# A change to a kernel

A Trainium2 kernel in raw Bass. Each change is traced through the code before it is run; then its result is given, and at the end why.

## The inputs

From the reference program:

~~~python
kernel_name = 'mk_flamingo_gated_d1_seqx_r8_2be15c'
~~~

The reference program's inputs, by name, type and shape:

~~~text
x: float32 [8, 128, 128]
ctx_1024: float32 [8, 128, 128]
g_xattn: float32 [1]
g_ffn: float32 [1]
L0_xattn_Wq: float32 [128, 128]
L0_xattn_bq: float32 [128]
L0_xattn_Wkv: float32 [128, 256]
L0_xattn_bkv: float32 [256]
L0_xattn_Wout: float32 [128, 128]
L0_xattn_bout: float32 [128]
L0_ffn_Wg: float32 [8, 128]
L0_ffn_W1: float32 [8, 512, 128]
L0_ffn_b1: float32 [8, 512]
L0_ffn_Wo: float32 [128, 256]
L0_ffn_bo: float32 [128]
~~~

## The kernel

This version passes the check below. Parts that the changes do not touch are left out, as marked.

~~~python
import concourse.bass as bass
from concourse import mybir
from contextlib import ExitStack
def flamingo_gated_block(nc, x, ctx_in, g_xattn, g_ffn, Wq, bq, Wkv, bkv, Wout, bout, Wg, W1, b1, Wo, bo, out):
    fp32, fp32r, u32 = mybir.dt.float32, mybir.dt.float32r, mybir.dt.uint32
    ALU, ACT, AX = mybir.AluOpType, mybir.ActivationFunctionType, mybir.AxisListType
    T, P, D = x.shape
    NH = 16
    HD = D // NH
    NG = 4
    HG = NH // NG
    GP = P // NG
    SCALE = float(HD) ** -0.5
    NE, H2, _ = W1.shape
    NC = H2 // P
    HH = H2 // 2
    PH = HH // NC
    LN_EPS, TOP_EPS = 1e-5, 1e-9
    T0 = 2
    RB = 4
    PAIRS = NE // 2
    GL = NE - 1
    es = ExitStack()
    with es:
        def sb(name, shape, dt=fp32):
            return es.enter_context(nc.sbuf_tensor(name, shape, dt))
        def sem(name):
            return es.enter_context(nc.semaphore(name))
# ... lines 29 to 56 left out
        wgT = sb("wgT", [D, NE])
# ... lines 58 to 84 left out
        xn2T = sb("xn2T", [D, 2, P])
        x_hi = sb("x_hi", [D, T, P], fp32r)
        x_lo = sb("x_lo", [D, T, P], fp32r)
        lg = sb("lg", [P, T, NE])
        lmax = sb("lmax", [P, RB])
        lsub = sb("lsub", [P, RB, NE])
        pe8 = sb("pe8", [P, RB, NE])
# ... lines 92 to 106 left out
        w_hi = sb("w_hi", [D, NE, H2], fp32r)
        w_lo = sb("w_lo", [D, NE, H2], fp32r)
        sig = sb("sig", [P, 3, 2, HH])
        gl = sb("gl", [P, GL, HH])
        gacc = sb("gacc", [P, 2, HH])
        gsum = sb("gsum", [P, 2, HH])
        gb = sb("gb", [P, HH])
# ... lines 114 to 116 left out
        ps = es.enter_context(nc.psum_tensor("ps", [P, 8, 512], fp32))
        MXB, SCB, PVB, AB, WB, OB = 0, 2, 4, 5, 6, 7
# ... lines 119 to 125 left out
        (s_setup, s_AT, s_AP, s_MX, s_mT, s_SC, s_PV, s_OT, s_aT, s_OP, s_XT, s_RT, s_WT, s_FF, s_GT, s_WO) = [
            sem(n) for n in ("s_setup", "s_AT", "s_AP", "s_MX", "s_mT", "s_SC", "s_PV", "s_OT", "s_aT", "s_OP",
                             "s_XT", "s_RT", "s_WT", "s_FF", "s_GT", "s_WO")]
        (a_tanh, a_setup, a_xc, a_hi, a_exp, a_o, a_aT, a_xT, a_lg, a_re, a_wh, a_sum, a_sig, a_gT) = [
            sem(n) for n in ("a_tanh", "a_setup", "a_xc", "a_hi", "a_exp", "a_o", "a_aT", "a_xT", "a_lg", "a_re",
                             "a_wh", "a_sum", "a_sig", "a_gT")]
        (v_chain, v_masks, v_idle, v_wqk, v_bout, v_var, v_xres, v_xn, v_qk, v_v, v_lo, v_max, v_mm, v_at, v_x1, v_var2, v_xn2,
         v_x2, v_route, v_comb, v_b1, v_wo, v_wl, v_woT, v_ones, v_g, v_gs, v_y) = [
            sem(n) for n in ("v_chain", "v_masks", "v_idle", "v_wqk", "v_bout", "v_var", "v_xres", "v_xn", "v_qk", "v_v", "v_lo",
                             "v_max", "v_mm", "v_at", "v_x1", "v_var2", "v_xn2", "v_x2", "v_route", "v_comb",
                             "v_b1", "v_wo", "v_wl", "v_woT", "v_ones", "v_g", "v_gs", "v_y")]
        (p_zero, p_ident, p_const, p_iota, p_rstd, p_km, p_qh, p_ql, p_rstd2, p_wa, p_acc, p_res, p_x1) = [
            sem(n) for n in ("p_zero", "p_ident", "p_const", "p_iota", "p_rstd", "p_km", "p_qh", "p_ql", "p_rstd2", "p_wa",
                             "p_acc", "p_res", "p_x1")]
        block = es.enter_context(nc.Block())
        def bc(ap, n):
            return ap.unsqueeze(2).to_broadcast([ap.shape[0], ap.shape[1], n])
        def rep(ap, n):
            return ap.unsqueeze(1).to_broadcast([ap.shape[0], n, ap.shape[1]])
        def on(t):
            return 0 <= t < T
        BUSY = (5, 1, 3, 2, 1, 3, 5, 4, 3)
        EARLY = 7
        ROUTE = {EARLY + 1: (2, 3), EARLY + 2: (4, 5), EARLY + 3: (6,), EARLY + 4: (7,), EARLY + 5: (8,),
                 EARLY + 6: (9, 10), EARLY + 7: (11,)}
        ROUTE_STAGES = 12
        steps = range(-2, T + 2)
        @block.sync
        def _(sp):
            xt = x.rearrange("t p d -> p t d")
            w1t = W1.rearrange("e (p c) d -> p e (c d)", c=NC)
            sp.dma_start(xs[:, 0:T0], xt[:, 0:T0]).then_inc(d_x[0], 16)
            sp.dma_start(wq[:, :], Wq).then_inc(d_wq, 16)
            sp.dma_start(bvb[:, :], bkv.partition_broadcast(P)).then_inc(d_bv, 16)
# ... lines 160 to 162 left out
            sp.dma_start(cs[:, T0:T], ctx_in.rearrange("t p d -> p t d")[:, T0:T]).then_inc(d_c[1], 16)
            sp.dma_start(b1s[:, :, :], b1.rearrange("e (p c) -> p e c", c=NC)).then_inc(d_b1, 16)
            sp.dma_start(wout[:, :], Wout).then_inc(d_wout, 16)
            sp.dma_start(bob[:, :], bo.partition_broadcast(P)).then_inc(d_bo, 16)
# ... lines 167 to 176 left out
        def _(pool):
# ... lines 178 to 194 left out
            def biased_w1(e):
                pool.wait_ge(v_b1, e + 1)
                w = w1[:, e, :].rearrange("p (c d) -> p c d", c=NC)
                nc.gpsimd.tensor_tensor(w, w, bc(w1b[:, e, :], D), ALU.add).then_inc(p_wa, 1)
            def masked(t):
                hm = bc(head_mask[:, :], P)
# ... lines 201 to 205 left out
                nc.gpsimd.tensor_tensor(k_hi_m[:, t % 2], rep(qk_hi[:, t % 3, 1, :].bitcast(fp32), HG), hm,
                                        ALU.mult).then_inc(p_km, 1)
                if t >= 3:
                    pool.wait_ge(s_SC, NG * (t - 2))
                nc.gpsimd.tensor_tensor(q_hi_m[:, t % 3], rep(qk_hi[:, t % 3, 0, :].bitcast(fp32), HG), hm,
                                        ALU.mult).then_inc(p_qh, 1)
                pool.wait_ge(v_lo, t + 1)
                nc.gpsimd.tensor_tensor(q_lo_m[:, t % 3], rep(qk_lo[:, t % 3, 0, :].bitcast(fp32), HG), hm,
                                        ALU.mult).then_inc(p_ql, 1)
                if t == 0:
                    pool.wait_ge(v_var, 2)
                    nc.gpsimd.tensor_tensor(rstd[:, T0:T], var_eps[:, T0:T], half_pow[:, T0:T],
                                            ALU.pow).then_inc(p_rstd, 1)
            def bias_residual(b):
                t = RB * b
                pool.wait_ge(v_route, ROUTE_STAGES * (b + 1))
                if b:
                    pool.wait_ge(p_res, 2 * b)
                nc.gpsimd.tensor_tensor(bo_share[:, :, :], rep(bob_t[:, :], RB), bc(scomb[:, t:t + RB], D),
                                        ALU.mult).then_inc(p_res, 1)
                pool.wait_ge(p_res, 2 * b + 1)
                nc.gpsimd.tensor_tensor(x1[:, t:t + RB, :], x1[:, t:t + RB, :], bo_share[:, :, :],
                                        ALU.add).then_inc(p_res, 1)
            for i in steps:
                if on(i + 2):
# ... lines 231 to 233 left out
                if i == -1:
                    pool.wait_ge(v_bout, 1)
                    nc.gpsimd.tensor_tensor(x1[:, :, :], xs[:, :, :], rep(boutb[:, :], T), ALU.add).then_inc(p_x1, 1)
                if i == T:
                    bias_residual(0)
# ... lines 239 to 243 left out
            for t in range(T):
                if t == RB:
                    bias_residual(1)
                for e in range(1, NE - 2):
                    pool.wait_ge(v_g, NE * t + e + 1)
                    if e > 1:
                        pool.wait_ge(p_acc, (NE - 3) * t + e - 1)
                    nc.gpsimd.tensor_tensor(gacc[:, t % 2, :], gacc[:, t % 2, :], gl[:, e % GL, :],
                                            ALU.add).then_inc(p_acc, 1)
        @block.scalar
        def _(act):
            ct = ctx_in.rearrange("t p d -> p t d")
            act.dma_start(cs[:, 0:T0], ct[:, 0:T0]).then_inc(d_c[0], 16)
            act.dma_start(wkv[:, :], Wkv).then_inc(d_wkv, 16)
            act.dma_start(bqk[:, 0:1], bq.unsqueeze(1)).then_inc(d_bqk, 16)
            act.dma_start(bqk[:, 1:3], bkv.rearrange("(d two) -> d two", two=2)).then_inc(d_bqk, 16)
            act.wait_ge(d_g, 32)
            nc.scalar.activation(tanh_g[:, :], gates[:, :], ACT.Tanh).then_inc(a_tanh, 1)
            def row_sum(e, c):
                if c == 0:
                    act.wait_ge(d_w1[e // 2], 16)
                if e >= 1 or c >= 1:
                    act.wait_ge(a_sum, NC * e + c)
                nc.scalar.activation(w_copy[:, :], w1[:, e, D * c:D * (c + 1)], ACT.Copy,
                                     accum_out=wsum[:, e, c:c + 1]).then_inc(a_sum, 1)
            def exp(t, g):
                act.wait_ge(s_SC, NG * t + g + 1)
                if t >= 2:
                    act.wait_ge(s_PV, NG * (t - 2) + g + 1)
                nc.scalar.activation(probs[:, t % 2, g, :], ps[:, SCB + g % 2, :], ACT.Exp).then_inc(a_exp, 1)
            def logits_out(t):
                act.wait_ge(s_RT, t + 1)
                nc.scalar.copy(lg[:, t, :], ps[:, OB, 0:NE]).then_inc(a_lg, 1)
            def router_exp(b):
                act.wait_ge(v_route, ROUTE_STAGES * b + 2)
                nc.scalar.activation(pe8[:, :, :], lsub[:, :, :], ACT.Exp).then_inc(a_re, 1)
            def sigmoid(n):
                act.wait_ge(s_FF, n + 1)
                if n >= 3:
                    act.wait_ge(v_g, 2 * (n - 2))
                b = 2 * (n % 3)
                nc.scalar.activation(
                    sig[:, n % 3, :, :].rearrange("p e (c h) -> p e c h", c=NC),
                    ps[:, b:b + 2, :].rearrange("p e (c h) -> p e c h", c=NC)[:, :, :, PH:P],
                    ACT.Sigmoid).then_inc(a_sig, 1)
            def hidden_out(t):
                act.wait_ge(s_GT, t + 1)
                if t >= 2:
                    act.wait_ge(s_WO, t - 1)
                nc.scalar.copy(gT[:, t % 2, :, :], ps[:, 6, 0:2 * P]).then_inc(a_gT, 1)
            for i in steps:
                if on(i + 2):
                    t = i + 2
                    act.wait_ge(s_AT, t + 1)
                    if t >= 2:
                        act.wait_ge(s_AP, t - 1)
                    nc.scalar.copy(xcT[:, t % 2, :], ps[:, AB, 0:2 * P]).then_inc(a_xc, 1)
                if on(i - 1):
                    t = i - 1
                    act.wait_ge(s_PV, NG * (t + 1))
                    if t >= 2:
                        act.wait_ge(s_OT, t - 1)
                    nc.scalar.copy(o_sb[:, t % 2, :, :], ps[:, PVB, :]).then_inc(a_o, 1)
                if 3 <= i < T + 1:
                    logits_out(i - 3)
# ... lines 309 to 315 left out
                if on(i + 2):
                    t = i + 2
                    act.wait_ge(v_qk, t + 1)
                    if t >= 3:
                        act.wait_ge(s_SC, NG * (t - 2))
                        act.wait_ge(p_ql, t - 2)
                    nc.scalar.copy(qk_hi[:, t % 3, :, :], qk[:, t % 2, :, :]).then_inc(a_hi, 1)
                if i > -2 and on(i + 2):
                    row_sum(i + 2, 1)
                if on(i):
                    act.wait_ge(s_WT, i + 1)
                    nc.scalar.copy(w_hi[:, i, :], ps[:, WB, :]).then_inc(a_wh, 1)
                if i == T:
                    sigmoid(1)
                    sigmoid(2)
                if on(i - 1):
                    t = i - 1
                    act.wait_ge(s_aT, t + 1)
                    if t >= 2:
                        act.wait_ge(s_OP, t - 1)
                    nc.scalar.copy(attT[:, t % 2, :], ps[:, OB, 0:P]).then_inc(a_aT, 1)
                if on(i):
                    exp(i, 2)
# ... lines 339 to 346 left out
                if i == -2:
                    for c in range(NC):
                        row_sum(0, c)
                if i == T:
                    sigmoid(3)
                    sigmoid(4)
                if on(i - 2):
                    t = i - 2
                    act.wait_ge(s_XT, t + 1)
                    if t >= 2:
                        act.wait_ge(s_RT, t - 1)
                        act.wait_ge(v_x2, t - 1)
                    nc.scalar.copy(xn2T[:, t % 2, :], ps[:, OB, 0:P]).then_inc(a_xT, 1)
                if i >= T:
                    sigmoid(5 + i - T)
                    logits_out(i - 2)
                if i == T + 1:
                    hidden_out(0)
            for n in range(EARLY, T * PAIRS):
                sigmoid(n)
                if n % PAIRS == 2:
                    hidden_out(n // PAIRS - 1)
                if n == EARLY:
                    router_exp(1)
            hidden_out(T - 1)
        @block.vector
        def _(dve):
            chain = [0]
            def link(ins):
                chain[0] += 1
                ins.then_inc(v_chain, 1)
                dve.wait_ge(v_chain, chain[0])
            def statistics(n, tiles):
                dve.wait_ge(d_x[n], 16)
                for t in tiles:
                    last = nc.vector.bn_stats(stats[:, t, :], xs[:, t, :])
                link(last)
                for t in tiles:
                    last = nc.vector.bn_aggr(mv[:, t, :], stats[:, t, :])
                link(last)
                nc.vector.tensor_scalar(var_eps[:, tiles[0]:tiles[-1] + 1], mv[:, tiles[0]:tiles[-1] + 1, 1],
                                        LN_EPS, None, ALU.add).then_inc(v_var, 1)
            nc.vector.memset(idle[:, :], 0.0).then_inc(v_idle, 1)
            statistics(0, range(0, T0))
# ... lines 391 to 393 left out
            nc.vector.tensor_reduce(row_mask[:, :], ident[:, :].rearrange("p (g c) -> p c g", g=NG)[:, 0:HG, :],
                                    AX.X, ALU.add).then_inc(v_masks, 1)
            link(nc.vector.tensor_reduce(group_mask[:, :], ident[:, :].rearrange("p (g c) -> p g c", g=NG),
                                         AX.X, ALU.add))
            nc.vector.tensor_copy(ones_r[:, :, :], bc(group_mask[:, :], P)).then_inc(v_ones, 1)
            def bias_shares(e):
                dve.wait_ge(a_sum, NC * (e + 1))
                if e == 0:
                    dve.wait_ge(d_b1, 16)
                link(nc.vector.tensor_tensor(w1b[:, e, :], b1s[:, e, :], wsum[:, e, :], ALU.subtract))
                nc.vector.tensor_scalar(w1b[:, e, :], w1b[:, e, :], 1.0 / D, None, ALU.mult).then_inc(v_b1, 1)
            def normalized(t):
                if t in (0, T0):
                    dve.wait_ge(p_rstd, 1 + (t == T0))
                if t >= 3:
                    dve.wait_ge(s_AT, t - 2)
                nc.vector.tensor_scalar(xn[:, t % 3, :], xs[:, t, :], mv[:, t, 0:1], rstd[:, t:t + 1],
                                        ALU.subtract, ALU.mult).then_inc(v_xn, 1)
            def maxima(t, g):
                dve.wait_ge(s_MX, NG * t + g + 1)
                if g == 0 and t >= 2:
                    dve.wait_ge(s_mT, t - 1)
                if g == 0 and t == 0:
                    dve.wait_ge(p_const, 4)
                nc.vector.tensor_reduce(neg_max[:, t % 2, GP * g:GP * g + HG],
                                        ps[:, MXB + g % 2, :].rearrange("p (r j) -> p r j", r=HG),
                                        AX.X, ALU.max, negate=True).then_inc(v_max, 1)
            def route(b, stages):
                t0 = RB * b
                L = lg[:, t0:t0 + RB, :]
                for k in stages:
                    if k > 0:
                        dve.wait_ge(v_route, ROUTE_STAGES * b + k)
                    if k == 0:
                        dve.wait_ge(a_lg, t0 + RB)
                        last = nc.vector.tensor_reduce(lmax[:, :], L, AX.X, ALU.max)
                    elif k == 1:
                        last = nc.vector.tensor_tensor(lsub[:, :, :], L, bc(lmax[:, :], NE), ALU.subtract)
                    elif k == 2:
                        dve.wait_ge(a_re, b + 1)
                        last = nc.vector.tensor_reduce(psum8[:, :], pe8[:, :, :], AX.X, ALU.add)
                    elif k == 3:
                        last = nc.vector.reciprocal(prec8[:, :], psum8[:, :])
                    elif k == 4:
                        last = nc.vector.tensor_tensor(pr8[:, :, :], pe8[:, :, :], bc(prec8[:, :], NE), ALU.mult)
                    elif k == 5:
                        for n in range(RB):
                            last = nc.vector.max(top8[:, n, :], pr8[:, n, :])
                    elif k == 6:
                        for n in range(RB):
                            nc.vector.max_index(idx8[:, n, :], top8[:, n, :], pr8[:, n, :])
                        last = nc.vector.tensor_tensor(s2[:, :], top8[:, :, 0], top8[:, :, 1], ALU.add)
                    elif k == 7:
                        nc.vector.tensor_copy(idxf[:, :, :], idx8[:, :, 0:2])
                        last = nc.vector.tensor_scalar(s2[:, :], s2[:, :], TOP_EPS, None, ALU.add)
                    elif k == 8:
                        if b == 0:
                            dve.wait_ge(p_iota, NE)
                        for n in range(2):
                            nc.vector.tensor_tensor(eq8[:, n, :, :], rep(iota8[:, :], RB), bc(idxf[:, :, n], NE),
                                                    ALU.is_equal)
                        last = nc.vector.reciprocal(r2[:, :], s2[:, :])
                    elif k == 9:
                        last = nc.vector.tensor_tensor(w2[:, :, :], top8[:, :, 0:2], bc(r2[:, :], 2), ALU.mult)
                    elif k == 10:
                        nc.vector.tensor_tensor(scomb[:, t0:t0 + RB], w2[:, :, 0], w2[:, :, 1], ALU.add)
                        for n in range(2):
                            last = nc.vector.tensor_tensor(eq8[:, n, :, :], eq8[:, n, :, :], bc(w2[:, :, n], NE),
                                                           ALU.mult)
                    else:
                        last = nc.vector.tensor_tensor(comb[:, t0:t0 + RB, :], eq8[:, 0, :, :], eq8[:, 1, :, :],
                                                       ALU.add)
                    last.then_inc(v_route, 1)
            def gated(n):
                t = n // PAIRS
                if n in (0, RB * PAIRS):
                    dve.wait_ge(v_route, ROUTE_STAGES * (n // (RB * PAIRS) + 1))
                dve.wait_ge(a_sig, n + 1)
                for e in (2 * (n % PAIRS), 2 * (n % PAIRS) + 1):
                    if e == 0:
                        dst = gacc[:, t % 2, :]
                        if t >= 2:
                            dve.wait_ge(v_gs, t - 1)
                    else:
                        dst = gl[:, e % GL, :]
                        if t >= 1 and e < NE - 2:
                            dve.wait_ge(p_acc, (NE - 3) * (t - 1) + e)
                    h4 = ps[:, 2 * (n % 3) + e % 2, :].rearrange("p (c h) -> p c h", c=NC)
                    nc.vector.scalar_tensor_tensor(
                        dst.rearrange("p (c h) -> p c h", c=NC), h4[:, :, 0:PH], comb[:, t, e:e + 1],
                        sig[:, n % 3, e % 2, :].rearrange("p (c h) -> p c h", c=NC),
                        ALU.mult, ALU.mult).then_inc(v_g, 1)
            def experts_sum(t):
                dve.wait_ge(v_g, NE * (t + 1))
                link(nc.vector.tensor_tensor(gb[:, :], gl[:, (NE - 2) % GL, :], gl[:, (NE - 1) % GL, :], ALU.add))
                dve.wait_ge(p_acc, (NE - 3) * (t + 1))
                if t >= 2:
                    dve.wait_ge(s_GT, t - 1)
                nc.vector.tensor_tensor(gsum[:, t % 2, :], gb[:, :], gacc[:, t % 2, :], ALU.add).then_inc(v_gs, 1)
            def result(t):
                if t % RB == 0:
                    dve.wait_ge(p_res, 2 * (t // RB + 1))
                dve.wait_ge(s_WO, t + 1)
                if t >= 2:
                    dve.wait_ge(d_out[t % 2], 16 * (t // 2))
                nc.vector.tensor_tensor(y[:, t % 2, :], ps[:, 7, 0:D], x1[:, t, :], ALU.add).then_inc(v_y, 1)
            normalized(0)
            normalized(1)
            dve.wait_ge(d_wq, 16)
            nc.vector.tensor_scalar(wqk[:, 0, :], wq[:, :], SCALE, None, ALU.mult)
            dve.wait_ge(d_wkv, 16)
            kv = wkv[:, :].rearrange("p (d two) -> p two d", two=2)
            nc.vector.tensor_copy(wqk[:, 1, :], kv[:, 0, :])
            nc.vector.tensor_copy(wv[:, :], kv[:, 1, :]).then_inc(v_wqk, 1)
            dve.wait_ge(d_bqk, 32)
            link(nc.vector.tensor_scalar(bqk[:, 0:1], bqk[:, 0:1], SCALE, None, ALU.mult))
            for i in steps:
                if i == 1:
                    dve.wait_ge(s_setup, 1)
                    nc.vector.tensor_copy(woT[:, :, :], ps[:, OB, 0:2 * P].rearrange("p (k d) -> p k d", k=2))
                    nc.vector.tensor_copy(wgT[:, :], ps[:, OB, 2 * P:2 * P + NE]).then_inc(v_woT, 1)
                if on(i + 1):
                    maxima(i + 1, 0)
                    maxima(i + 1, 1)
                if on(i - 1):
                    t = i - 1
                    dve.wait_ge(s_OT, t + 1)
                    o = ps[:, OB, :].rearrange("p (h c) -> p h c", c=GP)
                    if t >= 2:
                        dve.wait_ge(s_aT, t - 1)
                    link(nc.vector.reciprocal(rden[:, :], o[:, :, HD]))
                    nc.vector.tensor_tensor(att[:, t % 2, :].rearrange("p (h c) -> p h c", c=HD), o[:, :, 0:HD],
                                            bc(rden[:, :], HD), ALU.mult).then_inc(v_at, 1)
                if i == T - 2:
                    route(0, range(0, 2))
                if i == T - 1:
                    route(0, range(2, 8))
                if i == T:
                    gated(0)
                    gated(1)
                if on(i + 2):
                    t = i + 2
                    dve.wait_ge(s_AP, t + 1)
                    nc.vector.tensor_tensor(qk[:, t % 2, :, :], ps[:, AB, 0:2 * P].rearrange("p (k d) -> p k d", k=2),
                                            bc(bqk[:, 0:2], P), ALU.add).then_inc(v_qk, 1)
                    if t == 0:
                        dve.wait_ge(d_bv, 16)
                        dve.wait_ge(p_const, 5)
                    if t >= 3:
                        dve.wait_ge(s_PV, NG * (t - 2))
                    nc.vector.tensor_tensor(v_pad[:, t % 3, :, 0:HD],
                                            ps[:, AB, 2 * P:3 * P].rearrange("p (h c) -> p h c", c=HD),
                                            bvb[:, :].rearrange("p (h c two) -> p h c two", c=HD, two=2)[:, :, :, 1],
                                            ALU.add).then_inc(v_v, 1)
                if on(i + 1):
                    maxima(i + 1, 2)
                if i == 0:
                    dve.wait_ge(d_wout, 16)
                    nc.vector.tensor_scalar(wout_t[:, :], wout[:, :], tanh_g[:, 0:1], None, ALU.mult)
                    dve.wait_ge(d_bo, 16)
                    nc.vector.tensor_scalar(bob_t[:, :], bob[:, :], tanh_g[:, 1:2], None, ALU.mult).then_inc(v_xres, 1)
                    dve.wait_ge(d_wo, 16)
                    nc.vector.tensor_scalar(wo_t[:, :].rearrange("d (c p) -> d c p", c=NC),
                                            wo[:, :].rearrange("d (p c) -> d c p", c=NC),
                                            tanh_g[:, 1:2], None, ALU.mult).then_inc(v_wo, 1)
                if on(i + 2):
                    t = i + 2
# ... lines 561 to 576 left out
                if on(i - 1):
                    t = i - 1
                    dve.wait_ge(s_OP, t + 1)
                    if t == 0:
                        dve.wait_ge(p_x1, 1)
                    ins = nc.vector.tensor_tensor(x1[:, t, :], ps[:, OB, 0:D], x1[:, t, :], ALU.add)
                    ins.then_inc(v_x1, 1)
                    dve.wait_ge(v_x1, t + 1)
                    link(nc.vector.bn_stats(stats2[:, t % 2, :], x1[:, t, :]))
                    link(nc.vector.bn_aggr(mv2[:, t % 2, :], stats2[:, t % 2, :]))
                    nc.vector.tensor_scalar(var2[:, t % 2:t % 2 + 1], mv2[:, t % 2, 1:2], LN_EPS, None,
                                            ALU.add).then_inc(v_var2, 1)
                if i == T - 1:
                    route(0, range(8, ROUTE_STAGES))
                if i == T:
                    gated(2)
                if on(i + 1):
                    t = i + 1
                    dve.wait_ge(s_mT, t + 1)
                    if t >= 2:
                        dve.wait_ge(s_SC, NG * (t - 1))
                    nc.vector.tensor_tensor(max_m[:, t % 2, :, :], rep(ps[:, WB, 0:P], HG), bc(row_mask[:, :], P),
                                            ALU.mult).then_inc(v_mm, 1)
                if i == -1:
                    normalized(2)
                    dve.wait_ge(a_tanh, 1)
                    dve.wait_ge(d_bout, 16)
                    nc.vector.tensor_scalar(boutb[:, :], boutb[:, :], tanh_g[:, 0:1], None,
                                            ALU.mult).then_inc(v_bout, 1)
                if on(i + 4) and i > -2:
                    normalized(i + 4)
                if on(i - 1):
                    t = i - 1
                    dve.wait_ge(p_rstd2, t + 1)
                    if t >= 2:
                        dve.wait_ge(s_XT, t - 1)
                    nc.vector.tensor_scalar(xn2[:, t % 2, :], x1[:, t, :], mv2[:, t % 2, 0:1],
                                            rstd2[:, t % 2:t % 2 + 1], ALU.subtract, ALU.mult).then_inc(v_xn2, 1)
                if i == T:
                    gated(3)
                if on(i - 2):
                    t = i - 2
                    dve.wait_ge(a_xT, t + 1)
                    link(nc.vector.tensor_scalar(x_hi[:, t, :], xn2T[:, t % 2, :], 1.0, None, ALU.add))
                    nc.vector.scalar_tensor_tensor(x_lo[:, t, :], xn2T[:, t % 2, :], 1.0,
                                                   x_hi[:, t, :].bitcast(fp32), ALU.add,
                                                   ALU.subtract).then_inc(v_x2, 1)
                if i == T:
                    gated(4)
                    experts_sum(0)
                    gated(5)
                if i == T + 1:
                    gated(6)
                    route(1, range(0, 2))
            for n in range(EARLY, T * PAIRS):
                gated(n)
                if n in ROUTE:
                    route(1, ROUTE[n])
# ... lines 635 to 641 left out
        def _(pe):
            mm = nc.tensor.matmul
            def max_scores(t, g):
                n = NG * t + g
                if g == 0:
                    pe.wait_ge(p_km, t + 1)
                    if t == 0:
                        pe.wait_ge(v_ones, 1)
                if n >= 2:
                    pe.wait_ge(v_max, n - 1)
                r = slice(GP * g, GP * (g + 1))
                mm(ps[:, MXB + g % 2, :], qk_hi[r, t % 3, 0, :], k_hi_m[r, t % 2, :, :], start=True,
                   stop=True).then_inc(s_MX, 1)
            def scores(t, g):
                n = NG * t + g
# ... lines 657 to 661 left out
                o = ps[:, SCB + g % 2, :]
                mm(o, qk_hi[r, t % 3, 1, :], q_hi_m[r, t % 3, :, :], start=True, stop=False)
                mm(o, qk_hi[r, t % 3, 1, :], q_lo_m[r, t % 3, :, :], start=False, stop=False)
                mm(o, qk_lo[r, t % 3, 1, :], q_hi_m[r, t % 3, :, :], start=False, stop=False)
                if g == 0:
                    pe.wait_ge(v_mm, t + 1)
                mm(o, ones_r[:, g, :], max_m[:, t % 2, :, :], start=False, stop=True).then_inc(s_SC, 1)
            def weighted(t, g):
                pe.wait_ge(a_exp, NG * t + g + 1)
                if g == 0 and t >= 1:
                    pe.wait_ge(a_o, t)
                for r in range(HG):
                    last = mm(ps[GP * r:GP * (r + 1), PVB, P * g:P * (g + 1)], v_pad[:, t % 3, HG * g + r, :],
                              probs[:, t % 2, g, P * r:P * (r + 1)], start=True, stop=True)
                last.then_inc(s_PV, 1)
            def logits(t):
                pe.wait_ge(a_xT, t + 1)
                mm(ps[:, OB, 0:NE], xn2T[:, t % 2, :], wgT[:, :], start=True, stop=True).then_inc(s_RT, 1)
            def experts(n):
                t, j = n // PAIRS, n % PAIRS
                if j == 0:
                    pe.wait_ge(v_x2, t + 1)
                if n == 0:
                    pe.wait_ge(v_max, NG * T)
                if n == 1:
                    pe.wait_ge(a_exp, NG * T)
                if n == 2:
                    pe.wait_ge(a_o, T)
                if n >= 3:
                    pe.wait_ge(v_g, 2 * (n - 2))
                if t == 0:
                    pe.wait_ge(v_wl, 2 * j + 2)
                for e in (2 * j, 2 * j + 1):
                    o = ps[:, 2 * (n % 3) + e % 2, :]
                    mm(o, x_hi[:, t, :], w_hi[:, e, :], start=True, stop=False)
                    mm(o, x_hi[:, t, :], w_lo[:, e, :], start=False, stop=False)
                    last = mm(o, x_lo[:, t, :], w_hi[:, e, :], start=False, stop=True)
                last.then_inc(s_FF, 1)
            def down(t):
                pe.wait_ge(a_gT, t + 1)
                if t == 0:
                    pe.wait_ge(a_lg, T)
                else:
                    pe.wait_ge(v_y, t)
                for k in range(2):
                    last = mm(ps[:, 7, 0:D], gT[:, t % 2, k, :], woT[:, k, :], start=(k == 0), stop=(k == 1))
                last.then_inc(s_WO, 1)
            def turn(t):
                pe.wait_ge(v_gs, t + 1)
                if t >= 1:
                    pe.wait_ge(a_gT, t)
                for k in range(2):
                    last = nc.tensor.transpose(ps[:, 6, P * k:P * (k + 1)], gsum[:, t % 2, P * k:P * (k + 1)],
                                               ident[:, :])
                last.then_inc(s_GT, 1)
            def keep_busy(n):
                for _ in range(n):
                    mm(ps[:, OB, :], idle[:, 0:P], idle[:, :], start=True, stop=True)
            pe.wait_ge(v_idle, 1)
            keep_busy(BUSY[0])
            pe.wait_ge(p_ident, 1)
            for i in steps:
# ... lines 724 to 747 left out
                if on(i - 1):
# ... lines 749 to 752 left out
                    if t >= 2:
                        pe.wait_ge(a_lg, t - 1)
                    for g in range(NG):
                        last = nc.tensor.transpose(ps[:, OB, P * g:P * (g + 1)], o_sb[:, t % 2, g, :], ident[:, :])
                    last.then_inc(s_OT, 1)
                if i == T:
                    experts(2)
# ... lines 760 to 762 left out
                if on(i + 2):
# ... lines 764 to 769 left out
                    mm(ps[:, AB, P:2 * P], wqk[:, 1, :], cT, start=True, stop=True)
                    mm(ps[:, AB, 2 * P:3 * P], cT, wv[:, :], start=True, stop=True).then_inc(s_AP, 1)
                    if t < 2:
                        keep_busy(BUSY[2 + 2 * t])
                if on(i + 1):
                    max_scores(i + 1, 2)
                if on(i):
                    pe.wait_ge(p_wa, i + 1)
                    pe.wait_ge(v_mm, i + 1)
                    for c in range(NC):
                        last = nc.tensor.transpose(ps[:, WB, P * c:P * (c + 1)],
                                                   w1[:, i, D * c:D * (c + 1)], ident[:, :])
                    last.then_inc(s_WT, 1)
                if on(i - 1):
                    t = i - 1
                    pe.wait_ge(v_at, t + 1)
                    nc.tensor.transpose(ps[:, OB, 0:P], att[:, t % 2, :], ident[:, :]).then_inc(s_aT, 1)
                if i == T:
                    experts(3)
# ... lines 789 to 795 left out
                if on(i - 1):
                    t = i - 1
                    pe.wait_ge(a_aT, t + 1)
                    if t == 0:
                        pe.wait_ge(v_xres, 1)
                    mm(ps[:, OB, 0:D], attT[:, t % 2, :], wout_t[:, :], start=True, stop=True).then_inc(s_OP, 1)
                if i == -1:
                    keep_busy(BUSY[7])
                if on(i):
                    scores(i, 3)
                    weighted(i, 2)
                if i == T - 1:
                    experts(0)
                if on(i - 2):
                    t = i - 2
                    if i == T:
                        experts(4)
                    if on(i - 1):
                        pe.wait_ge(v_x1, i)
                    if t >= 1:
                        pe.wait_ge(a_lg, t)
                    pe.wait_ge(v_xn2, t + 1)
                    nc.tensor.transpose(ps[:, OB, 0:P], xn2[:, t % 2, :], ident[:, :]).then_inc(s_XT, 1)
                if on(i + 1):
                    t = i + 1
                    pe.wait_ge(v_max, NG * (t + 1))
                    if t >= 1:
                        pe.wait_ge(v_wl, t)
                    nc.tensor.transpose(ps[:, WB, 0:P], neg_max[:, t % 2, :], ident[:, :]).then_inc(s_mT, 1)
                if i == -1:
                    keep_busy(BUSY[8])
                if i >= T:
                    experts(5 + i - T)
                    logits(i - 2)
                if i == T + 1:
                    turn(0)
                if i == 0:
                    pe.wait_ge(v_wo, 1)
                    for k in range(2):
                        nc.tensor.transpose(ps[:, OB, k * D:(k + 1) * D], wo_t[:, k * P:(k + 1) * P], ident[:, :])
                    pe.wait_ge(d_wg, 16)
                    nc.tensor.transpose(ps[:, OB, 2 * P:2 * P + NE], wg[:, :], ident[0:NE, 0:NE]).then_inc(s_setup, 1)
            for n in range(EARLY, T * PAIRS):
                experts(n)
                if n % PAIRS == 2:
                    turn(n // PAIRS - 1)
                if n % PAIRS == 3:
                    down(n // PAIRS - 1)
            turn(T - 1)
            down(T - 1)
_INS = ["x", "ctx_1024", "g_xattn", "g_ffn", "L0_xattn_Wq", "L0_xattn_bq", "L0_xattn_Wkv", "L0_xattn_bkv",
        "L0_xattn_Wout", "L0_xattn_bout", "L0_ffn_Wg", "L0_ffn_W1", "L0_ffn_b1", "L0_ffn_Wo", "L0_ffn_bo"]
def kernel(**inputs):
# ... lines 849 to 853 left out
    for name in _INS:
        a = np.ascontiguousarray(inputs[name])
        arrays[f"in_{name}"] = a
        args.append(nc.dram_tensor(f"in_{name}", a.shape, mybir.dt.from_np(a.dtype), kind="ExternalInput").ap())
    shape = inputs["x"].shape
    out = nc.dram_tensor("out", shape, mybir.dt.float32, kind="ExternalOutput").ap()
# ... lines 860 to 863 left out
~~~

## The check

Each version is built for the chip and then run in the instruction-level simulator with its race detector on. The run must end, and the outputs must be finite and agree with the reference within bounds. A version can fail by a data race, a semaphore race, a deadlock, NaN or inf, wrong values, a read of memory that it has not written, or a refusal by the build. The simulator fills memory that was never written with NaN and refuses most reads of bytes that still belong to an earlier tile.

## Change 1, to the kernel above

~~~diff
--- before.py
+++ after.py
@@ -144,7 +144,7 @@
             return ap.unsqueeze(1).to_broadcast([ap.shape[0], n, ap.shape[1]])
         def on(t):
             return 0 <= t < T
-        BUSY = (5, 1, 3, 2, 1, 3, 5, 4, 3)
+        BUSY = (9, 1, 3, 2, 1, 3, 5, 4, 3)
         EARLY = 7
         ROUTE = {EARLY + 1: (2, 3), EARLY + 2: (4, 5), EARLY + 3: (6,), EARLY + 4: (7,), EARLY + 5: (8,),
                  EARLY + 6: (9, 10), EARLY + 7: (11,)}
@@ -273,19 +273,20 @@
                 nc.scalar.activation(probs[:, t % 2, g, :], ps[:, SCB + g % 2, :], ACT.Exp).then_inc(a_exp, 1)
             def logits_out(t):
                 act.wait_ge(s_RT, t + 1)
-                nc.scalar.copy(lg[:, t, :], ps[:, OB, 0:NE]).then_inc(a_lg, 1)
+                nc.scalar.copy(lg[:, t, :], ps[:, OB, P:P + NE]).then_inc(a_lg, 1)
             def router_exp(b):
                 act.wait_ge(v_route, ROUTE_STAGES * b + 2)
-                nc.scalar.activation(pe8[:, :, :], lsub[:, :, :], ACT.Exp).then_inc(a_re, 1)
+                nc.scalar.activation(pe8[:, :, :], lsub[:, :, :], ACT.Sigmoid if b else ACT.Exp).then_inc(a_re, 1)
             def sigmoid(n):
-                act.wait_ge(s_FF, n + 1)
                 if n >= 3:
                     act.wait_ge(v_g, 2 * (n - 2))
-                b = 2 * (n % 3)
-                nc.scalar.activation(
-                    sig[:, n % 3, :, :].rearrange("p e (c h) -> p e c h", c=NC),
-                    ps[:, b:b + 2, :].rearrange("p e (c h) -> p e c h", c=NC)[:, :, :, PH:P],
-                    ACT.Sigmoid).then_inc(a_sig, 1)
+                for e in ((0, 2),) if n < T * PAIRS - 1 else ((0, 1), (1, 2)):
+                    act.wait_ge(s_FF, 2 * n + e[1])
+                    b = 2 * (n % 3)
+                    nc.scalar.activation(
+                        sig[:, n % 3, e[0]:e[1], :].rearrange("p e (c h) -> p e c h", c=NC),
+                        ps[:, b + e[0]:b + e[1], :].rearrange("p e (c h) -> p e c h", c=NC)[:, :, :, PH:P],
+                        ACT.Sigmoid).then_inc(a_sig, 1)
             def hidden_out(t):
                 act.wait_ge(s_GT, t + 1)
                 if t >= 2:
@@ -357,10 +358,12 @@
                         act.wait_ge(s_RT, t - 1)
                         act.wait_ge(v_x2, t - 1)
                     nc.scalar.copy(xn2T[:, t % 2, :], ps[:, OB, 0:P]).then_inc(a_xT, 1)
-                if i >= T:
-                    sigmoid(5 + i - T)
-                    logits_out(i - 2)
+                if i == T:
+                    sigmoid(5)
                 if i == T + 1:
+                    logits_out(T - 2)
+                    sigmoid(6)
+                    logits_out(T - 1)
                     hidden_out(0)
             for n in range(EARLY, T * PAIRS):
                 sigmoid(n)
@@ -431,6 +434,10 @@
                         last = nc.vector.tensor_tensor(lsub[:, :, :], L, bc(lmax[:, :], NE), ALU.subtract)
                     elif k == 2:
                         dve.wait_ge(a_re, b + 1)
+                        if b:
+                            link(nc.vector.tensor_scalar(lsub[:, :, :], pe8[:, :, :], -1.0, 1.0, ALU.mult, ALU.add))
+                            link(nc.vector.reciprocal(lsub[:, :, :], lsub[:, :, :]))
+                            link(nc.vector.tensor_tensor(pe8[:, :, :], pe8[:, :, :], lsub[:, :, :], ALU.mult))
                         last = nc.vector.tensor_reduce(psum8[:, :], pe8[:, :, :], AX.X, ALU.add)
                     elif k == 3:
                         last = nc.vector.reciprocal(prec8[:, :], psum8[:, :])
@@ -470,6 +477,11 @@
                     dve.wait_ge(v_route, ROUTE_STAGES * (n // (RB * PAIRS) + 1))
                 dve.wait_ge(a_sig, n + 1)
                 for e in (2 * (n % PAIRS), 2 * (n % PAIRS) + 1):
+                    if n == T * PAIRS - 1 and e == NE - 1:
+                        dve.wait_ge(v_g, NE * T - 1)
+                        dve.wait_ge(p_acc, (NE - 3) * T)
+                        link(nc.vector.tensor_tensor(gb[:, :], gl[:, (NE - 2) % GL, :], gacc[:, t % 2, :], ALU.add))
+                        dve.wait_ge(a_sig, n + 2)
                     if e == 0:
                         dst = gacc[:, t % 2, :]
                         if t >= 2:
@@ -484,12 +496,15 @@
                         sig[:, n % 3, e % 2, :].rearrange("p (c h) -> p c h", c=NC),
                         ALU.mult, ALU.mult).then_inc(v_g, 1)
             def experts_sum(t):
+                rest = gl[:, (NE - 1) % GL, :]
                 dve.wait_ge(v_g, NE * (t + 1))
-                link(nc.vector.tensor_tensor(gb[:, :], gl[:, (NE - 2) % GL, :], gl[:, (NE - 1) % GL, :], ALU.add))
-                dve.wait_ge(p_acc, (NE - 3) * (t + 1))
+                if t < T - 1:
+                    link(nc.vector.tensor_tensor(gb[:, :], gl[:, (NE - 2) % GL, :], rest, ALU.add))
+                    dve.wait_ge(p_acc, (NE - 3) * (t + 1))
+                    rest = gacc[:, t % 2, :]
                 if t >= 2:
                     dve.wait_ge(s_GT, t - 1)
-                nc.vector.tensor_tensor(gsum[:, t % 2, :], gb[:, :], gacc[:, t % 2, :], ALU.add).then_inc(v_gs, 1)
+                nc.vector.tensor_tensor(gsum[:, t % 2, :], gb[:, :], rest, ALU.add).then_inc(v_gs, 1)
             def result(t):
                 if t % RB == 0:
                     dve.wait_ge(p_res, 2 * (t // RB + 1))
@@ -531,6 +546,7 @@
                 if i == T:
                     gated(0)
                     gated(1)
+                    gated(2)
                 if on(i + 2):
                     t = i + 2
                     dve.wait_ge(s_AP, t + 1)
@@ -588,8 +604,6 @@
                                             ALU.add).then_inc(v_var2, 1)
                 if i == T - 1:
                     route(0, range(8, ROUTE_STAGES))
-                if i == T:
-                    gated(2)
                 if on(i + 1):
                     t = i + 1
                     dve.wait_ge(s_mT, t + 1)
@@ -605,6 +619,8 @@
                                             ALU.mult).then_inc(v_bout, 1)
                 if on(i + 4) and i > -2:
                     normalized(i + 4)
+                if i == T:
+                    gated(3)
                 if on(i - 1):
                     t = i - 1
                     dve.wait_ge(p_rstd2, t + 1)
@@ -612,8 +628,6 @@
                         dve.wait_ge(s_XT, t - 1)
                     nc.vector.tensor_scalar(xn2[:, t % 2, :], x1[:, t, :], mv2[:, t % 2, 0:1],
                                             rstd2[:, t % 2:t % 2 + 1], ALU.subtract, ALU.mult).then_inc(v_xn2, 1)
-                if i == T:
-                    gated(3)
                 if on(i - 2):
                     t = i - 2
                     dve.wait_ge(a_xT, t + 1)
@@ -676,7 +690,9 @@
                 last.then_inc(s_PV, 1)
             def logits(t):
                 pe.wait_ge(a_xT, t + 1)
-                mm(ps[:, OB, 0:NE], xn2T[:, t % 2, :], wgT[:, :], start=True, stop=True).then_inc(s_RT, 1)
+                if t >= 1:
+                    pe.wait_ge(a_lg, t)
+                mm(ps[:, OB, P:P + NE], xn2T[:, t % 2, :], wgT[:, :], start=True, stop=True).then_inc(s_RT, 1)
             def experts(n):
                 t, j = n // PAIRS, n % PAIRS
                 if j == 0:
@@ -695,8 +711,7 @@
                     o = ps[:, 2 * (n % 3) + e % 2, :]
                     mm(o, x_hi[:, t, :], w_hi[:, e, :], start=True, stop=False)
                     mm(o, x_hi[:, t, :], w_lo[:, e, :], start=False, stop=False)
-                    last = mm(o, x_lo[:, t, :], w_hi[:, e, :], start=False, stop=True)
-                last.then_inc(s_FF, 1)
+                    mm(o, x_lo[:, t, :], w_hi[:, e, :], start=False, stop=True).then_inc(s_FF, 1)
             def down(t):
                 pe.wait_ge(a_gT, t + 1)
                 if t == 0:
@@ -813,7 +828,7 @@
                     if on(i - 1):
                         pe.wait_ge(v_x1, i)
                     if t >= 1:
-                        pe.wait_ge(a_lg, t)
+                        pe.wait_ge(a_xT, t)
                     pe.wait_ge(v_xn2, t + 1)
                     nc.tensor.transpose(ps[:, OB, 0:P], xn2[:, t % 2, :], ident[:, :]).then_inc(s_XT, 1)
                 if on(i + 1):
@@ -824,9 +839,12 @@
                     nc.tensor.transpose(ps[:, WB, 0:P], neg_max[:, t % 2, :], ident[:, :]).then_inc(s_mT, 1)
                 if i == -1:
                     keep_busy(BUSY[8])
-                if i >= T:
-                    experts(5 + i - T)
-                    logits(i - 2)
+                if i == T:
+                    experts(5)
+                if i == T + 1:
+                    logits(T - 2)
+                    experts(6)
+                    logits(T - 1)
                 if i == T + 1:
                     turn(0)
                 if i == 0:
~~~

### Trace

1. Hunks in order.
- `BUSY[0]` 5 to 9: more warm-up matmuls in bank OB=7.
- `logits_out`: reads bank 7 columns P:P+NE.
- `router_exp`: Sigmoid for b=1, writing `pe8`.
- `sigmoid`: waits `s_FF` at 2n+e[1]; n=T*PAIRS-1 becomes two instructions and two `a_sig` increments.
- ACT tail: `logits_out(T - 2)` moves to i=T+1.
- `route` k=2: three linked DVE operations on `lsub` and `pe8` when b=1.
- `gated`: last expert gets an early `gb` sum and an `a_sig` wait.
- `experts_sum`: a short form for t=T-1.
- `gated(2)` and `gated(3)` move earlier at i=T.
- `logits`: writes bank 7 columns P:P+NE, with an `a_lg` wait.
- `experts`: `s_FF` increments twice per n.
- XT transpose waits `a_xT` instead of `a_lg`.
- PE tail: `logits(T - 2)` moves to i=T+1, before `experts(6)`.

2. Constants. Two route batches of RB=4 cover the tiles, so T=8, PAIRS=4 and NE=8, hence T*PAIRS=32. From bank widths P=128 and H2=512, so NC=4. The warm-up writes happen before the first real OB value; nine instead of five identical writes on one queue alter nothing read later.

3. `s_FF` counts. `experts(0)` gives 2, `experts(15)` gives 32, `experts(31)` gives 63 then 64. `sigmoid(0)` waits 2, `sigmoid(15)` waits 32, and `sigmoid(31)` waits 63 for bank 2, then 64 for bank 3. All printed `s_FF` increments come from PE matmuls, which the Trainium skill's TensorE page says complete in program order. Thus 63 means exactly that bank 2 is finished. ACT reading bank 2 while PE writes bank 3 uses different banks. The size-one slice `ps[:, b + e[0]:b + e[1], :]` keeps four dimensions after the rearrange on both sides.

4. `a_sig` and the last pair. `gated(31)` waits 32, met by the first half, and handles e=6 into `gl[6]`. For e=7 it waits `v_g` at 63 (8*7+7=63), then `p_acc` at 40. Pool gives five increments a tile, 5*8=40, and its last needs `v_g` 62, so nothing circular arises. `gb` becomes `gl[6] + gacc[1]`, linked. Then `a_sig` 33 covers `sig[:, 1, 1]`. e=7 writes `gl[0]`, and `experts_sum(7)` waits `v_g` 64 and adds `gb` to `gl[0]`. All eight terms enter once. The removed `p_acc` wait for t=7 is made up by the one before `gb`. Could `gl[0]` still have a Pool reader? Pool reads e=1..5, slots 1..5, so no.

5. Router batch 1. `lsub` is logits minus maximum, so at most 0, and s=sigmoid is at most 0.5. DVE forms 1-s, its reciprocal, and s/(1-s), which equals exp(lsub). At the maximum 0.5/0.5=1. The denominator is at least 0.5, so no inf. Overwriting `lsub` follows `dve.wait_ge(a_re, b + 1)`, which is ACT's completed read, and each step is linked. `ALU.mult, ALU.add` with immediates gives -s+1 as needed.

6. Moves of `gated(2)` and `gated(3)` at i=8. `gated(2)` needs `sigmoid(2)`, which ACT issues before the `attT` copy. `experts(2)` waits `a_o` 8 and is on PE before the att transpose. DVE has already issued `v_at` 8, so no circle. `gated(3)` needs `experts(3)`, placed before the OP matmul, with `v_g` 2 from `gated(0)`. ACT reaches `sigmoid(3)` after `attT`, whose `s_aT` 8 is available. DVE then does xn2(7), used by PE only at i=9. `experts(4)` waits `v_g` 4 and `experts(5)` waits 6, both supplied before they are needed. Four ACT lines blocks are left out, but no printed line closes a loop.

7. XT transpose without `a_lg`, steady state. At i=5, t=3: the wait was `a_lg` 3. Earlier in the same iteration PE runs `pe.wait_ge(a_lg, t - 1)` with t=4, also 3, before the OT transposes. At i=8 that wait gives 6, the same as the old one. The PE call for early logits is in unprinted lines, but it must stand ahead of that wait. Up to i=8 nothing is lost.

8. i=9. `on(i - 1)` is false. XT transpose(7) waits `a_xT` 7, so ACT has finished reading xn2T(6). `logits_out(5)` finished at i=8 and `logits(6)` has not been issued, so this transpose finds bank 7 free.

9. Next on PE at i=9 is `logits(T - 2)`, t=6. Its waits are `pe.wait_ge(a_xT, 7)` and `pe.wait_ge(a_lg, 6)`. Both are already met before the transpose. It writes bank 7 columns 128:136, all 128 partitions. Meanwhile ACT, released by `s_XT` 8, runs `nc.scalar.copy(xn2T[:, t % 2, :], ps[:, OB, 0:P])` with t=7, reading bank 7 columns 0:128. Does anything make `logits(6)` follow that copy? It would take `a_xT` 8, and that is awaited only by `logits(7)`, after `experts(6)`. Does anything make the copy follow `logits(6)`? The copy waits `s_RT` at t-1=6, which `logits(5)` meets; `logits(6)` gives 7. Neither direction is ordered.

10. The bytes are disjoint, so the values survive: the transpose data in columns 0:128 is not overwritten, and xn2T slot 0, read by `logits(6)`, is not slot 1 that the copy writes. However, the Trainium skill's PSUM page states that a TensorE write and a ScalarE read of one bank and quadrant at once are a collision even at disjoint columns, and that guarding must be by bank. The old code had the matching wait: `logits_out(6)` ended before transpose(7), and `logits(7)` waited for `a_xT` 8. The copy starts at the transpose's completion, just when the queued small matmul comes through, so overlap in time is likely.

11. Remaining places. `logits(7)` waits `a_xT` 8 and `a_lg` 7, so bank 7 is quiet. `route(1, ...)` waits `a_lg` 8, reached by ACT after `sigmoid(6)`, which needs `experts(6)` and `v_g` 8 from `gated(3)`. `gated(6)` precedes the route call on DVE and `sigmoid(6)` is available to it. `down(0)` waits `a_lg` 8 before writing bank 7. No deadlock shows.

12. Weighing. Counts, arithmetic and progress close. The one open fault is in step 9: PE write of `ps[:, OB, P:P + NE]` against ACT read of `ps[:, OB, 0:P]` in the same bank, unordered. A detector looking at bytes alone would let it by, and the values would be right; one looking at banks would report it. The forecast is a PSUM bank conflict, with real doubt over the detector's granularity.

Verdict before the run: it fails with a data race (chance of passing: 42 in 100).

### Result

The version failed with a data race.

~~~text
PsumBankConflict: PSUM bank conflict (core 0): Activation READ(ps) and the earlier PE WRITE(ps) both use PSUM bank 7, partitions 0-31, and nothing orders them: the earlier instruction is PE instruction #501 and engine Activation is only synchronized with PE instructions through #500.
Prior Instruction I-2242 :  PE Matmult wait:S[a_lg]>=6 out=[dt.float32@ps_set+3712:[[4096, 128], [1, 8]]] in=[dt.float32@wgT_set:[[8, 128], [1, 8]], dt.float32@xn2T_set:[[256, 128], [1, 128]]] start_tensor_calc=True stop_tensor_calc=True tile_size=(128, 128) tile_position=(0, 0)  update:S[s_RT]++1
Current Instruction I-651 : ACT TensorCopy wait:S[v_x2]>=6 out=[dt.float32@xn2T_set+128:[[256, 128], [1, 128]]] in=[dt.float32@ps_set+3584:[[4096, 128], [1, 128]]]  update:S[a_xT]++1
~~~

## Trying a fix

Step 9 found it. PE #501 is `logits(T - 2)`, waiting `a_lg` 6 and writing bank 7; I-651 is the `xn2T` copy for t=7, synchronized only through #500, the transpose. `logits(T - 2)` must wait for `a_xT` at T, because that copy's completion is the missing order.

~~~diff
--- before.py
+++ after.py
@@ -843,4 +843,5 @@
                     experts(5)
                 if i == T + 1:
+                    pe.wait_ge(a_xT, T)
                     logits(T - 2)
                     experts(6)
~~~

The eighth `a_xT` increment is the copy for t=7, so the write to columns P:P+NE now follows its read. The copy needs `s_XT` 8, `s_RT` 6 and `v_x2` 6, all supplied without `logits(T - 2)`, so the wait closes no circle. `logits(T - 1)` still waits `a_lg` 7. The remaining risk is a later fault hidden by this one, around the split last sigmoid or the rewritten router exponential; their counts close on paper. Chance of passing: 88 in 100.

The patched version passed the check.

The pass confirms that waiting for `a_xT` at `T` orders the two uses of bank 7 and opens no deadlock; the patched version was not run on a chip. The patch cures the fault. It gives up the overlap of `logits(T - 2)`, and of `experts(6)` queued behind it, with the last `xn2T` copy. An ACT wait for `s_RT` at `T - 1` before that copy would order the pair the other way, so the "must wait" of the try is too strong: either order would do (the other was not run).

## Why change 1 failed

The deciding rule, from the message and the Trainium skill's PSUM page, is that a TensorE write and a ScalarE read are kept apart by bank and quadrant, disjoint columns included. Before the change, `logits(6)` ran at `i` = 8 and transpose(7) waited for `a_lg` 7, so both were ordered before the copy. A run on a chip could go wrong when the accesses coincide: the page gives `PSUM_COLLISION` and wrong read data (not run).

The trace in hindsight. The forecast of the change was right, and step 9 decided it by showing that neither access awaits the other. Its "awaited only by `logits(7)`" holds for PE; DVE also waits for `a_xT` 8, which does not order the matmul. Step 10 is false at "The bytes are disjoint, so the values survive": the Trainium skill's PSUM page says that colliding readers mostly get wrong data, at disjoint columns too. Step 12 repeats this with "the values would be right"; that holds for byte contents, not for a colliding read on a chip. Step 8 is wrong at "ACT has finished reading xn2T(6)": that copy reads bank 7 and writes `xn2T`; its conclusion that the bank is free stands. The result settles the doubt about granularity: for two different engines in PSUM the check works by bank and partitions, not by bytes. The pass of the patched version bears out steps 4, 5 and 11 as far as the simulator goes. Step 7 leaned on an unprinted early `logits` call, and step 6 rested on left-out ACT lines, which it miscounted: the ACT program has two left-out runs (309 to 315 and 339 to 346), not four.

To carry over. When a PSUM result moves to other columns of a shared bank and its old wait is dropped or its call moved later, check that any two accesses by different engines (PE writes, ACT or DVE reads and writes) to one bank and quadrant are ordered, either way round, disjoint columns included.
